# A change to a kernel

A Trainium2 kernel in raw Bass. Each change is traced through the code before it is run; then its result is given, and at the end why.

## The inputs

From the reference program:

~~~python
kernel_name = 'mk_gnn_preln_d1_gnn_r8_954763'
_drawn_inputs = setup_inputs
def setup_inputs(seed: int=0):
    np.random.seed(seed)
    _w = jnp.asarray
    def _rec_inputs():
        import jax
        import jax.numpy as jnp
        _gk = jax.random.key(seed)
        x = -0.000202 + 1 * jax.random.normal(jax.random.fold_in(_gk, 1), (12500, 128), jnp.float32)
        src = jax.random.randint(jax.random.fold_in(_gk, 2), (400000,), 0, 12500, jnp.int32)
        dst = jax.random.randint(jax.random.fold_in(_gk, 3), (400000,), 0, 12500, jnp.int32)
        _o = jnp.argsort(dst, stable=True)
        src = src[_o]
        dst = dst[_o]
        return (x, src, dst)
    x, src, dst = _rec_inputs()
    def _L0_gnn_setup():
        import jax, jax.numpy as jnp
        import numpy as np
        N_NODES = 6250
        N_EDGES = 100000
        DIM = 128
        BN_EPS = 1e-05
        key = jax.random.key(seed)
        ks = jax.random.split(key, 12)
        d = DIM
        s = 1.0 / np.sqrt(d)
        x = jax.random.normal(ks[0], (N_NODES, d), dtype=jnp.float32)
        edge_index = jax.random.randint(ks[1], (2, N_EDGES), 0, N_NODES, dtype=jnp.int64)
        W_msg = jax.random.uniform(ks[2], (d, d), jnp.float32, -s, s)
        b_msg = jax.random.uniform(ks[3], (d,), jnp.float32, -s, s)
        sa = 1.0 / np.sqrt(2 * d)
        W_att = jax.random.uniform(ks[4], (2 * d, 1), jnp.float32, -sa, sa)
        b_att = jax.random.uniform(ks[5], (1,), jnp.float32, -sa, sa)
        W_ih = jax.random.uniform(ks[6], (3 * d, d), jnp.float32, -s, s)
        b_ih = jax.random.uniform(ks[7], (3 * d,), jnp.float32, -s, s)
        W_hh = jax.random.uniform(ks[8], (3 * d, d), jnp.float32, -s, s)
        b_hh = jax.random.uniform(ks[9], (3 * d,), jnp.float32, -s, s)
        gamma = jnp.ones((d,), jnp.float32)
        beta = jnp.zeros((d,), jnp.float32)
        return {'x': x, 'edge_index': edge_index, 'W_msg': W_msg, 'b_msg': b_msg, 'W_att': W_att, 'b_att': b_att, 'W_ih': W_ih, 'b_ih': b_ih, 'W_hh': W_hh, 'b_hh': b_hh, 'gamma': gamma, 'beta': beta}
    _L0_gnn_all = _L0_gnn_setup()
    _L0_gnn_in = {k: v for k, v in _L0_gnn_all.items() if k in ('W_msg', 'b_msg', 'W_att', 'b_att', 'W_ih', 'b_ih', 'W_hh', 'b_hh', 'gamma', 'beta')}
    del _L0_gnn_all
    return {'x': x, 'src': src, 'dst': dst, 'L0_gnn_W_msg': _L0_gnn_in['W_msg'], 'L0_gnn_b_msg': _L0_gnn_in['b_msg'], 'L0_gnn_W_att': _L0_gnn_in['W_att'], 'L0_gnn_b_att': _L0_gnn_in['b_att'], 'L0_gnn_W_ih': _L0_gnn_in['W_ih'], 'L0_gnn_b_ih': _L0_gnn_in['b_ih'], 'L0_gnn_W_hh': _L0_gnn_in['W_hh'], 'L0_gnn_b_hh': _L0_gnn_in['b_hh'], 'L0_gnn_gamma': _L0_gnn_in['gamma'], 'L0_gnn_beta': _L0_gnn_in['beta']}
def setup_inputs(seed=0):
    import zlib
    import numpy as np
    out = dict(_drawn_inputs(seed))
    spreads = {'L0_gnn_gamma': (1.0, 0.2), 'L0_gnn_beta': (0.0, 0.1)}
    factors = {'L0_gnn_b_ih': 4.688, 'L0_gnn_b_hh': 4.889}
    for name, (base, spread) in spreads.items():
        noise = np.random.default_rng([zlib.crc32(name.encode()), seed]).standard_normal(out[name].shape)
        drawn = base * np.exp(spread * noise) if base else spread * noise
        out[name] = jnp.asarray(drawn.astype(out[name].dtype))
    for name, factor in factors.items():
        out[name] = (out[name] * factor).astype(out[name].dtype)
    return out
~~~

## The kernel

This version passes the check below. Parts that the changes do not touch are left out, as marked.

~~~python
from contextlib import ExitStack
import concourse.bass as bass
from concourse import mybir
F32 = mybir.dt.float32
BF16 = mybir.dt.bfloat16
I32 = mybir.dt.int32
U32 = mybir.dt.uint32
ALU = mybir.AluOpType
ACT = mybir.ActivationFunctionType
AX_X = mybir.AxisListType.X
ENGINE = mybir.EngineType
P = 128
CHUNK = 512
TPC = CHUNK // P
EPS = 1e-5
BLOCKS = 51
UNITS = BLOCKS + 1
STEPS_U = 40
SET = 40
GROUP = 10
GROUPS_S = SET // GROUP
SPARSE = 1520
SETS = SPARSE // SET
GROUPS = SPARSE // GROUP
LAST_TILES = 10
WIN = 64
PAIR = 2
PAIRS_B = P // PAIR
BATCH = 8
BEATS = PAIRS_B // BATCH
PER_BEAT = STEPS_U // BEATS
PARTS = 36
PARTS_AT = 3
DENSE_AT = 7
SET_LAG = 2
GRU_AT = (2, 10, 18, 26, 33)
RZ_AT = (8, 16, 23, 32, 39)
U_AT = (10, 18, 25, 34, 40)
N_AT = (13, 21, 28, 37, 43)
NEW_AT = (15, 23, 30, 39, 45)
NEW_BACK_AT = 22
ROWS_RING = 10
GATES_RING = 8
GATES_EARLY = 8
ZEROED = 384
STEP = 128
BOUNDED = "node ids: 0 to the number of nodes by their definition, then held at the first dense node"
def first_tile(u):
    return (SPARSE - LAST_TILES) * u // BLOCKS if u <= BLOCKS else SPARSE
def tiles_before(u, s):
    n = first_tile(u + 1) - first_tile(u)
    return first_tile(u) + (min(s, n) if u == BLOCKS else s * n // STEPS_U)
def tile_at(u, s):
    t = tiles_before(u, s)
    return t if tiles_before(u, s + 1) > t else None
def groups_before(u, s):
    if u == BLOCKS and s > LAST_TILES + SET_LAG:
        return GROUPS
    return GROUPS_S * (max(0, tiles_before(u, s) - SET_LAG) // SET)
def scattered_at(t):
    k, i = t // SET, t % SET
    if k == 0 or i > 3:
        return (t,)
    return ((), (), (t - 2, t - 1), (t - 1, t))[i]
def groups_needed(j):
    return min(GROUPS, 16 * (j // 5) + (6, 9, 12, 15, 18)[j % 5])
def gru_jobs(steps):
    jobs, at, gathered = [], {}, 0
    for u in range(UNITS):
        for slot, s in enumerate(GRU_AT):
            if slot in ((4,) if u == BLOCKS else (1, 3)):
                continue
            ready = sum(1 for j in range(gathered, steps) if groups_needed(j) <= groups_before(u, s))
            if slot == 0 and u >= 2:
                job = ("dense", u - 2)
            elif slot and ready >= (2 if slot == 2 and u < BLOCKS else 1):
                job = ("gather", gathered)
                gathered += 1
            else:
                continue
            at[u, slot] = len(jobs)
            jobs.append(job)
    jobs.append(("dense", BLOCKS - 1))
    jobs += [("gather", j) for j in range(gathered, steps)]
    return jobs, at
def dense_at(u, s):
    return (u + 1, s - DENSE_AT) if s >= DENSE_AT else (u, s + STEPS_U - DENSE_AT)
def slices_of(part, total):
    return range(part * total // PARTS, (part + 1) * total // PARTS)
def up(n, m):
    return -(-n // m) * m
def tiles_of(width):
    return [(j, min(P, width - j * P)) for j in range(-(-width // P))]
def wait_reuse(engine, semaphore, times):
    if not (isinstance(times, int) and times <= 0):
        engine.wait_ge(semaphore, times)
def gnn_program(nc, x, src, dst, W_msg, b_msg, W_att, b_att, W_ih, b_ih, W_hh, b_hh, gamma, beta, out):
    NODES, D = x.shape
    EDGES = src.shape[0]
    assert D == P and EDGES % P == 0
    TILES = EDGES // P
    ROW = D + 1
    WIDE = D + 2
    HI = -(-NODES // P)
    CHUNKS = -(-NODES // CHUNK)
    LAST = NODES - (CHUNKS - 1) * CHUNK
    D0 = NODES - BLOCKS * P
    GEDGES = GROUP * P
    GROWS = GROUPS // 2
    STEPS = -(-D0 // STEP)
    LAST_STEP = D0 - (STEPS - 1) * STEP
    KEYS = 2 * HI
    QCOLS = -(-BLOCKS * PAIRS_B // P)
    QHALF = -(-QCOLS // 2)
    HALVES = (range(0, QHALF), range(QHALF, QCOLS))
    TURNS = -(-QHALF // 4)
    TURNED = 12 + 2 * TURNS
    ALL_TURNED = TURNED + 2 * TURNS
    QTILES = QCOLS * P
    COARSE = next(r for r in range(P, 0, -1) if TILES % r == 0)
    FINE = TILES // COARSE
    JOBS, JOB_AT = gru_jobs(STEPS)
    B_FIRST = up(D0 + P, CHUNK) // P
# ... lines 124 to 128 left out
    table = nc.dram_tensor("node_table", (NODES, ROW), F32, kind="Internal").ap()
    hT_dram = nc.dram_tensor("hT_spill", (P, NODES), F32, kind="Internal").ap()
    b_dram = nc.dram_tensor("dst_scores", (HI * P,), F32, kind="Internal").ap()
    idx_dram = nc.dram_tensor("sparse_src", (P, SPARSE), U32, kind="Internal").ap()
    rel_dram = nc.dram_tensor("sparse_dst", (P, SPARSE), F32, kind="Internal").ap()
    lo_dram = nc.dram_tensor("dense_lo", (P, QTILES), BF16, kind="Internal").ap()
    key_dram = nc.dram_tensor("dense_key", (P, 2 * QTILES), BF16, kind="Internal").ap()
    hn_dram = nc.dram_tensor("dense_new", (P, BLOCKS * P), F32, kind="Internal").ap()
    slow_agg = nc.dram_tensor("slow_agg", (NODES, D), F32, kind="Internal").ap()
    b_row = b_dram.rearrange("(o n) -> o n", o=1)
    b_col = b_dram.rearrange("(n o) -> n o", o=1)
    def width_of(c):
        return LAST if c == CHUNKS - 1 else CHUNK
    with ExitStack() as ctx:
        def sb(name, shape, dt=F32):
            return ctx.enter_context(nc.sbuf_tensor(name, shape, dt))
        def sem(name):
            return ctx.enter_context(nc.semaphore(name))
        def sems(name, n):
            return [sem(f"{name}{i}") for i in range(n)]
        AGG_W = up(D0 + WIN, 4)
        A_W = HI * P
        A1_AT, A0_AT = AGG_W, AGG_W + A_W
        M_AT = A0_AT + A_W
        big = sb("big", [P, M_AT + HI * WIDE])
        def part(at, width, rows=P):
            return big[0:rows, at:at + width]
        agg = part(0, AGG_W)
        LN_AT, KEY_AT = (A0_AT, A1_AT) if BLOCKS % 2 else (A1_AT, A0_AT)
# ... lines 158 to 160 left out
        def place(width, rows=P):
            spot[0] += width
            return part(spot[0] - width, width, rows)
# ... lines 164 to 203 left out
        X_AT = up(NODES, P)
        x_again = part(X_AT, HI * P).rearrange("p (t d) -> p t d", d=P)
        X_EARLY = (A0_AT - X_AT) // CHUNK
        X_DMAS = CHUNKS - 1 + len(tiles_of(LAST))
# ... lines 208 to 223 left out
        s_h = place(P)
        ones_end = place(P)
        ident_end = place(P)
        small = sb("small", [P, 12])
        eps, b_rz, gamma_c, beta_c = small[:, 0:1], small[:, 1:3], small[:, 3:4], small[:, 4:5]
        bad_row, bn_mv, bn = small[:, 5:6], small[:, 6:8], small[:, 8:12]
        ones = sb("ones", [P, P])[:, :]
        ident = sb("ident", [P, P])[:, :]
        lane = sb("lane", [P, WIN])
        lane_lo = sb("lane_lo", [P, P, 2], BF16)
        lane_key = sb("lane_key", [P, KEYS], BF16)
        gates = sb("gates", [P, 6, P])
        b_gates = sb("b_gates", [P, 6])
        group_at = sb("group_at", [1, GROUPS], I32)
        bad = sb("bad", [P, 6])
        bad_all = sb("bad_all", [1, 1], I32)
        set_idx = sb("set_idx", [P, 2, SET], U32)
        set_rel = sb("set_rel", [P, 2, SET])
        set_lo = sb("set_lo", [P, 2, PAIRS_B], BF16)
        set_key = sb("set_key", [P, 2, 2 * PAIRS_B], BF16)
        set_score = sb("set_score", [P, 2, P])
        set_win = sb("set_win", [P, 2, GROUPS_S, WIN])
        row_ring = sb("row_ring", [P, ROWS_RING, ROW])
        gate_ring = sb("gate_ring", [P, GATES_RING, WIN])
        lo_hot = sb("lo_hot", [P, 2, BATCH // 2, P, 2], BF16)
        key_hot = sb("key_hot", [P, 2, BATCH, HI, 2], BF16)
        h_blk = sb("h_blk", [P, 2, P])
        n_blk = sb("n_blk", [P, P])
        z_blk = sb("z_blk", [P, P])
        agg_blk = sb("agg_blk", [P, P])
        bn_all = sb("bn_all", [P, BLOCKS + STEPS, 6])
        ps = ctx.enter_context(nc.psum_tensor("ps", [P, 8, 512], F32))
        AM_BANK, SP_BANK, LANE_BANK, GRU_BANK = 4, 5, 6, 7
        def ps_rows(b, j):
            return ps[:, 2 + 2 * b + j // 2, (j % 2) * 256:(j % 2) * 256 + WIDE]
        def ps_pairs(q, j):
            return ps[:, 2 * (q % 2) + j // 2, (j % 2) * 256:(j % 2) * 256 + KEYS].rearrange("p (h w) -> p h w", w=2)
        def ps_quad(q):
            return ps[:, 2 * (q % 2):2 * (q % 2) + 2, :].rearrange("p b (t k) -> p (b t) k", t=2)[:, :, 0:KEYS].rearrange(
                "p t (h w) -> p h t w", w=2)
        def ps_window(g):
            return ps[:, SP_BANK, (g % GROUPS_S) * WIN:(g % GROUPS_S + 1) * WIN]
        ps_lane_lo = ps[:, LANE_BANK, 0:P]
        ps_lane_key = ps[:, LANE_BANK, P:P + HI]
        def turn_bank(e):
            return 6 + e % 2 if e < 11 else e % 2 if e < TURNED else (AM_BANK, GRU_BANK)[e % 2]
        def gru_sums(w):
            return [ps[:, GRU_BANK, g * P:g * P + w] for g in range(4)]
        table_consts = sem("table_consts")
        gru_consts = sem("gru_consts")
        ones_made = sem("ones_made")
        consts_made = sem("consts_made")
# ... lines 276 to 310 left out
        bad_summed = sem("bad_summed")
        bad_known = sem("bad_known")
        bases_made = sem("bases_made")
        b_rz_made = sem("b_rz_made")
        agg_zeroed = sem("agg_zeroed")
        set_loaded = sems("set_loaded", 2)
        keys_loaded = sems("keys_loaded", 2)
        score_loaded = sems("score_loaded", 2)
        lanes_kept = sem("lanes_kept")
        gathered = sems("gathered", ROWS_RING)
        gates_ready = sem("gates_ready")
        masks_ready = sem("masks_ready")
        tiles_summed = sem("tiles_summed")
        groups_added = sem("groups_added")
        hots_ready = sem("hots_ready")
        pairs_built = sem("pairs_built")
        pairs_kept = sem("pairs_kept")
        gates_dense = sem("gates_dense")
        block_parts = sem("block_parts")
# ... lines 330 to 372 left out
        def if_slow(eng, engine):
            eng.wait_ge(bad_known, 1)
            _, (total,) = nc.values_load_multi_w_load_instructions(
                bad_all[0:1, 0:1], engines=[engine], min_val=0, max_val=EDGES,
                skip_runtime_bounds_check_because="a count of windows: 0 to their number")
            register = eng.alloc_register(f"slow_{engine.name}")
            eng.reg_mov(register, total)
            return eng.If_ne(register, 0)
        def group_bases(first, n, engine):
            _, values = nc.values_load_multi_w_load_instructions(
                group_at[0:1, bass.ds(first, n)], engines=[engine], min_val=0, max_val=D0,
                skip_runtime_bounds_check_because=BOUNDED)
            return list(values)
        def set_ready(engine, k):
            engine.wait_ge(set_loaded[k % 2], 16 * (2 + GROUPS_S) * (k // 2 + 1))
        def keys_ready(engine, b):
            engine.wait_ge(keys_loaded[b % 2], 32 * (b // 2 + 1))
        def nodes_of(k):
            kind, i = JOBS[k]
            return (D0 + i * P, P) if kind == "dense" else (i * STEP, min(STEP, D0 - i * STEP))
        def entry_of(k):
            kind, i = JOBS[k]
            return i if kind == "dense" else BLOCKS + i
        def new_at(k):
            kind, i = JOBS[k]
            at, w = nodes_of(k)
            return h_blk[:, k % 2, :] if kind == "dense" and i < BLOCKS - 2 else part(at, w)
        def job_at(u, s, steps):
            for slot, step in enumerate(steps):
                v = u - (step // STEPS_U)
                if s == step % STEPS_U and (v, slot) in JOB_AT:
                    return JOB_AT[v, slot]
            return None
        def all_slow_tiles(eng, slow_tile):
            slow_tile(0, 0)
            slow_tile(0, 1)
            with eng.Fori(1, TILES // 2) as q:
                slow_tile(q, 0)
                slow_tile(q, 1)
            slow_tile(TILES // 2, 0)
        block = ctx.enter_context(nc.Block())
        @block.sync
        def _(sp):
            def load_x(c):
                wait_reuse(sp, z_done, c - 3)
                if width_of(c) == CHUNK:
                    sp.dma_start(xbuf[:, c % 4, :, :], x[c * CHUNK:(c + 1) * CHUNK, :].rearrange("(t p) d -> p t d", p=P)
                                 ).then_inc(x_loaded[c % 4], 16)
                else:
                    for j, n in tiles_of(LAST):
                        sp.dma_start(xbuf[0:n, c % 4, j, :], x[c * CHUNK + j * P:c * CHUNK + j * P + n, :]
                                     ).then_inc(x_loaded[c % 4], 16)
            def store_h(c):
                sp.wait_ge(h_done, c + 1)
                sp.dma_start(hT_dram[:, c * CHUNK:c * CHUNK + width_of(c)], hbuf[:, c % 2, 0:width_of(c)]
                             ).then_inc(h_stored[c % 2], 16)
            def store_rows(c):
                sp.wait_ge(rows_done, c + 1)
                if width_of(c) == CHUNK:
                    sp.dma_start(table[c * CHUNK:(c + 1) * CHUNK, :].rearrange("(t p) d -> p t d", p=P),
                                 m_all[:, c * TPC:(c + 1) * TPC, 0:ROW]).then_inc(table_stored, 16)
                else:
                    for j, n in tiles_of(LAST):
                        sp.dma_start(table[c * CHUNK + j * P:c * CHUNK + j * P + n, :],
                                     m_all[0:n, c * TPC + j, 0:ROW]).then_inc(table_stored, 16)
            def store_scores(half):
                rows = (slice(0, B_FIRST), slice(B_FIRST, HI))[half]
                sp.wait_ge(edges_kept, 11 + half)
                sp.dma_start(b_dram.rearrange("(h p) -> h p", p=P)[rows, :], b_turned[half]
                             ).then_inc(scores_stored[half], 16)
            def store_dense(half):
                q = HALVES[half]
                sp.wait_ge(edges_kept, (TURNED, ALL_TURNED)[half])
                sp.dma_start(lo_dram[:, q[0] * P:(q[-1] + 1) * P], lo_out[half].bitcast(BF16)[:, 0:len(q) * P]
                             ).then_inc(dense_stored[half], 16)
                sp.dma_start(key_dram[:, 2 * q[0] * P:2 * (q[-1] + 1) * P], key_out[half].bitcast(BF16)[:, 0:2 * len(q) * P]
                             ).then_inc(dense_stored[half], 16)
            def load_set(k):
                sp.dma_start(set_idx[:, k % 2, :], idx_dram[:, k * SET:(k + 1) * SET]).then_inc(set_loaded[k % 2], 16)
                sp.dma_start(set_rel[:, k % 2, :], rel_dram[:, k * SET:(k + 1) * SET]).then_inc(set_loaded[k % 2], 16)
                for g, base in enumerate(group_bases(k * GROUPS_S, GROUPS_S, ENGINE.SP)):
                    sp.dma_start(set_win[:, k % 2, g, :], b_row[:, bass.ds(base, WIN)].broadcast_to((P, WIN))
                                 ).then_inc(set_loaded[k % 2], 16)
            def load_keys(b):
                sp.dma_start(set_lo[:, b % 2, :], lo_dram[:, b * PAIRS_B:(b + 1) * PAIRS_B]).then_inc(keys_loaded[b % 2], 16)
                sp.dma_start(set_key[:, b % 2, :], key_dram[:, 2 * b * PAIRS_B:2 * (b + 1) * PAIRS_B]
                             ).then_inc(keys_loaded[b % 2], 16)
            def load_score(b):
                sp.dma_start(set_score[:, b % 2, :], b_row[:, D0 + b * P:D0 + (b + 1) * P].broadcast_to((P, P))
                             ).then_inc(score_loaded[b % 2], 16)
            def load_h(k):
                at, w = nodes_of(k)
                sp.dma_start(h_blk[:, k % 2, 0:w], hT_dram[:, at:at + w]).then_inc(h_loaded[k % 2], 16)
            def after_new(k):
                kind, b = JOBS[k]
                sp.wait_ge(new_done, k + 1)
                if kind == "dense" and b < BLOCKS - 2:
                    sp.dma_start(hn_dram[:, b * P:(b + 1) * P], h_blk[:, k % 2, :]).then_inc(new_stored, 16)
                    sp.wait_ge(new_stored, 16 * (b + 1))
                if k + 2 < len(JOBS):
                    load_h(k + 2)
# ... lines 474 to 516 left out
            def x_rows(c):
                return x[c * CHUNK:(c + 1) * CHUNK, :].rearrange("(p t) d -> p t d", t=TPC)
            def load_x_again(c):
                if width_of(c) == CHUNK:
                    sp.dma_start(x_again[:, c * TPC:(c + 1) * TPC, :], x_rows(c)).then_inc(x_back, 16)
                else:
                    for j, n in tiles_of(LAST):
                        sp.dma_start(x_again[0:n, c * TPC + j, :], x[c * CHUNK + j * P:c * CHUNK + j * P + n, :]
                                     ).then_inc(x_back, 16)
            def free_part(b, end):
                h = -(-(end - (LN_AT, KEY_AT)[b % 2]) // P)
                return next(i for i in range(PARTS) if slices_of(i, HI).stop >= h)
            def x_parts(b, s):
                chunks = range(X_EARLY) if b == BLOCKS - 2 else range(X_EARLY, CHUNKS)
                return [c for c in chunks if free_part(b, X_AT + (c + 1) * CHUNK) + PARTS_AT == s]
            for u in range(UNITS):
# ... lines 533 to 538 left out
                for s in range(STEPS_U):
                    t = tile_at(u, s)
                    if t is not None and t % SET == 0 and t and t // SET + 1 < SETS:
                        sp.wait_ge(tiles_summed, t)
                        load_set(t // SET + 1)
                    k = job_at(u, s, NEW_AT)
                    if k is not None:
                        after_new(k)
                    if u == BLOCKS - 1 and s == NEW_BACK_AT:
                        sp.wait_ge(block_parts, PARTS * (BLOCKS - 2) + free_part(BLOCKS - 2, D0 + (BLOCKS - 2) * P) + 1)
                        sp.dma_start(part(D0 + P, (BLOCKS - 3) * P), hn_dram[:, P:(BLOCKS - 2) * P]).then_inc(new_back, 16)
                    for c in x_parts(u - 1, s) if u >= BLOCKS - 1 else ():
                        sp.wait_ge(block_parts, PARTS * (u - 1) + s - PARTS_AT + 1)
                        load_x_again(c)
                    if u == BLOCKS and s == LAST_TILES + SET_LAG + 1:
                        sp.wait_ge(groups_added, GROUPS)
                        sp.dma_start(part(D0, P), hn_dram[:, 0:P]).then_inc(new_back, 16)
            with if_slow(sp, ENGINE.SP):
                sp.wait_ge(new_back, 32)
                sp.wait_ge(new_done, len(JOBS))
                sp.wait_ge(slow_zeroed, 1)
                for t in range(HI):
                    n = min(P, NODES - t * P)
                    sp.dma_start(slow_agg[t * P:t * P + n, :], s_zero[0:n, :]).then_inc(slow_cleared, 16)
                sp.wait_ge(slow_cleared, 16 * HI)
                def slow_tile(q, par):
                    t = 2 * q + par
                    wait_reuse(sp, slow_scattered[1 - par], (q + par) * 16)
                    sp.sem_inc(waits_passed, 1)
                    sp.dma_start(s_edge_i[:, 0:1], src[bass.ds(t * P, P)].rearrange("(e o) -> e o", o=1)
                                 ).then_inc(slow_src[par], 16)
                    sp.dma_start(s_edge_i[:, 1:2], dst[bass.ds(t * P, P)].rearrange("(e o) -> e o", o=1)
                                 ).then_inc(slow_dst[par], 16)
                    sp.dma_start(s_dstrow_i, dst[bass.ds(t * P, P)].rearrange("(o e) -> o e", o=1).broadcast_to((P, P))
                                 ).then_inc(slow_dsts[par], 16)
# ... lines 574 to 576 left out
                def slow_step(k, at, w, dense):
                    wait_reuse(sp, slow_new, k)
                    sp.sem_inc(waits_passed, 1)
                    if dense is not None:
                        wait_reuse(sp, slow_stored, dense * 16)
                        sp.sem_inc(waits_passed, 1)
                    sp.dma_start(s_nodes[0:w, :], slow_agg[bass.ds(at, w), :]).then_inc(slow_nodes, 16)
                    sp.dma_start(s_h[:, 0:w], hT_dram[:, bass.ds(at, w)]).then_inc(slow_nodes, 16)
                    if dense is not None:
                        sp.wait_ge(slow_new, k + 1)
                        sp.sem_inc(waits_passed, 1)
                        sp.dma_start(hn_dram[:, bass.ds(dense * P, P)], s_h).then_inc(slow_stored, 16)
# ... lines 589 to 607 left out
            sp.wait_ge(o_stored, 16 * (CHUNKS - 1 + len(tiles_of(LAST))))
        @block.gpsimd
        def _(pool):
            nc.gpsimd.memset(ones, 1.0).then_inc(ones_made, 1)
            nc.gpsimd.memset(eps[:, :], EPS).then_inc(consts_made, 1)
            nc.gpsimd.memset(b_table[:, D:ROW], 0.0).then_inc(consts_made, 1)
            nc.gpsimd.memset(bad[:, :], 0.0).then_inc(consts_made, 1)
            nc.gpsimd.iota(q_at, [[PAIR * P, QCOLS]], base=D0, channel_multiplier=PAIR,
                           allow_small_or_imprecise_dtypes=True).then_inc(consts_made, 1)
            nc.gpsimd.iota(lane[:, :], [[1, WIN]], base=0, channel_multiplier=0,
                           allow_small_or_imprecise_dtypes=True).then_inc(consts_made, 1)
            nc.gpsimd.iota(lane_lo[:, :, :], [[1, P], [0, 2]], base=0, channel_multiplier=0,
                           allow_small_or_imprecise_dtypes=True).then_inc(consts_made, 1)
            nc.gpsimd.iota(lane_key[:, :], [[1, KEYS]], base=0, channel_multiplier=0,
                           allow_small_or_imprecise_dtypes=True).then_inc(consts_made, 1)
            nc.gpsimd.memset(m_all[:, HI - 1, :], 0.0).then_inc(consts_made, 1)
            nc.gpsimd.memset(agg[:, 0:ZEROED], 0.0).then_inc(consts_made, 1)
            pool.wait_ge(ones_made, 1)
            nc.gpsimd.affine_select(out=ident, in_=ones, compare_op=ALU.is_equal, fill=0.0, base=0,
                                    pattern=[[1, P]], channel_multiplier=-1).then_inc(consts_made, 1)
            nc.gpsimd.memset(row_next, float(NODES)).then_inc(q_line_made, 1)
            nc.gpsimd.iota(starts[:, FINE:FINE + 1], [[0, 1]], base=0, channel_multiplier=FINE,
                           allow_small_or_imprecise_dtypes=True).then_inc(q_line_made, 1)
            nc.gpsimd.iota(q_line, [[PAIR, QCOLS * P]], base=D0, channel_multiplier=0,
                           allow_small_or_imprecise_dtypes=True).then_inc(q_line_made, 1)
            def found(c):
                return bass.IndirectOffsetOnAxis(ap=q_idx.bitcast(U32)[:, c:c + 1], axis=0)
            def half_of(buffers, half, width):
                n = len(HALVES[half])
                return buffers[half].bitcast(I32)[:, 0:n * width].rearrange("p (c e) -> p c e", e=width)
            by_tile = dst.rearrange("(t e) -> t e", e=P)
            for half in range(2):
                rows = half_of(wins, half, P)
                pool.wait_ge(tiles_found, half + 1)
                for i, c in enumerate(HALVES[half]):
                    nc.gpsimd.indirect_dma_start(rows[:, i, :], None, by_tile, found(c)).then_inc(tile_gathered[half], 16)
            for half in range(2):
                pool.wait_ge(tile_gathered[half], 16 * len(HALVES[half]))
# ... lines 646 to 651 left out
            for t in range(SPARSE):
                if t % SET == 0:
                    set_ready(pool, t // SET)
                wait_reuse(pool, tiles_summed, t + 1 - ROWS_RING)
                nc.gpsimd.indirect_dma_start(
                    row_ring[:, t % ROWS_RING, :], None, table,
                    bass.IndirectOffsetOnAxis(ap=set_idx[:, t // SET % 2, t % SET:t % SET + 1], axis=0)
                ).then_inc(gathered[t % ROWS_RING], 16)
            pool.wait_ge(block_parts, PARTS * BLOCKS)
            nc.gpsimd.memset(ones_end, 1.0).then_inc(ident_made, 1)
            pool.wait_ge(ident_made, 1)
            nc.gpsimd.affine_select(out=ident_end, in_=ones_end, compare_op=ALU.is_equal, fill=0.0, base=0,
                                    pattern=[[1, P]], channel_multiplier=-1).then_inc(ident_made, 1)
            with if_slow(pool, ENGINE.Pool):
                pool.wait_ge(slow_cleared, 16 * HI)
                def slow_tile(q, par):
                    def edge(i):
                        return bass.IndirectOffsetOnAxis(ap=s_idx[:, i:i + 1], axis=0)
                    pool.wait_ge(slow_idx, 2 * q + (par + 1))
                    pool.sem_inc(waits_passed, 1)
                    nc.gpsimd.indirect_dma_start(s_row, None, table, edge(0)).then_inc(slow_rows[par], 16)
                    nc.gpsimd.indirect_dma_start(s_score, None, b_col, edge(1)).then_inc(slow_scores[par], 16)
                    nc.gpsimd.indirect_dma_start(s_agg, None, slow_agg, edge(1)).then_inc(slow_aggs[par], 16)
                    pool.wait_ge(slow_made, 2 * q + (par + 1))
                    pool.sem_inc(waits_passed, 1)
                    nc.gpsimd.indirect_dma_start(slow_agg, edge(1), s_new, None).then_inc(slow_scattered[par], 16)
                all_slow_tiles(pool, slow_tile)
        @block.scalar
        def _(act):
# ... lines 681 to 704 left out
            def cast_lo(half):
                act.wait_ge(lo_made, half + 1)
                cols = slice(0, len(HALVES[half]) * P)
                nc.scalar.copy(near[half][:, cols], near[half].bitcast(I32)[:, cols]).then_inc(lo_cast, 1)
# ... lines 709 to 760 left out
            def gate(t):
                wait_reuse(act, tiles_summed, t + 1 - GATES_RING)
                if t % SET == 0:
                    set_ready(act, t // SET)
                act.wait_ge(gathered[t % ROWS_RING], 16 * (t // ROWS_RING + 1))
                nc.scalar.activation(gate_ring[:, t % GATES_RING, :], set_win[:, t // SET % 2, t % SET // GROUP, :], ACT.Sigmoid,
                                     bias=row_ring[:, t % ROWS_RING, D:ROW]).then_inc(gates_ready, 1)
            def dense_gate(b, h):
                return nc.scalar.activation(a_buf[b % 2][:, h, :], set_score[:, b % 2, :], ACT.Sigmoid, bias=m_all[:, h, D:ROW])
            def gru_rz(k, w):
                act.wait_ge(gru_summed, k + 1)
                wait_reuse(act, new_done, k)
                nc.scalar.activation(n_blk[:, 0:w], gru_sums(w)[0], ACT.Sigmoid, bias=b_rz[:, 0:1])
                nc.scalar.activation(z_blk[:, 0:w], gru_sums(w)[1], ACT.Sigmoid, bias=b_rz[:, 1:2]).then_inc(rz_done, 1)
            def gru_n(k, w):
                act.wait_ge(u_done, k + 1)
                nc.scalar.activation(n_blk[:, 0:w], n_blk[:, 0:w], ACT.Tanh, bias=b_gates[:, 2:3]).then_inc(n_done, 1)
# ... lines 778 to 820 left out
                def slow_tile(q, par):
                    act.wait_ge(slow_rows[par], q * 16 + 16)
                    act.wait_ge(slow_scores[par], q * 16 + 16)
                    nc.scalar.activation(s_att, s_row[:, D:ROW], ACT.Sigmoid, bias=s_score).then_inc(slow_att, 1)
                all_slow_tiles(act, slow_tile)
                def slow_step(k, w):
                    act.wait_ge(slow_sums, k + 1)
                    nc.scalar.activation(n_blk[:, 0:w], gru_sums(w)[0], ACT.Sigmoid, bias=b_rz[:, 0:1])
                    nc.scalar.activation(z_blk[:, 0:w], gru_sums(w)[1], ACT.Sigmoid, bias=b_rz[:, 1:2]
                                         ).then_inc(slow_rz, 1)
                    act.wait_ge(slow_u, k + 1)
                    nc.scalar.activation(n_blk[:, 0:w], n_blk[:, 0:w], ACT.Tanh, bias=b_gates[:, 2:3]).then_inc(slow_n, 1)
# ... lines 833 to 848 left out
        def _(dve):
            made = [0]
            def link(ins):
                made[0] += 1
                ins.then_inc(line, 1)
                dve.wait_ge(line, made[0])
            def at(row, width):
                return row.unsqueeze(2).broadcast_to((P, row.shape[1], width))
            def cols_of(half):
                return slice(HALVES[half][0], HALVES[half][-1] + 1)
            def grid(buffer, half, width):
                n = len(HALVES[half])
                return buffer[:, 0:n * width].rearrange("p (c e) -> p c e", e=width)
            def find_starts():
                dve.wait_ge(starts_loaded, 64)
                dve.wait_ge(q_line_made, 3)
                nc.vector.tensor_copy(starts[:, 0:FINE], dst_tiles.rearrange("r (f e) -> r f e", e=P)[:, :, 0])
                link(nc.vector.tensor_copy(row_first, dst_tiles[:, 0:1]))
                nc.vector.memset(row_first[0:1, :], -1.0)
                link(nc.vector.tensor_copy(row_next[0:COARSE - 1, :], next_i[0:COARSE - 1, :]))
            def count_below(half, rows, width):
                cols, below = cols_of(half), grid(cmps, half, width)
                link(nc.vector.tensor_tensor(below, grid(rows.bitcast(I32), half, width), at(q_at[:, cols], width), ALU.is_lt))
                link(nc.vector.tensor_reduce(q_cnt[:, cols], below, AX_X, ALU.add))
                return cols
# ... lines 874 to 887 left out
            def find_firsts(half):
                dve.wait_ge(tile_gathered[half], 16 * len(HALVES[half]))
                cols = count_below(half, wins[half], P)
                link(nc.vector.scalar_tensor_tensor(out=q_first[:, cols], in0=q_tile[:, cols], scalar=float(P),
                                                    in1=q_cnt[:, cols], op0=ALU.mult, op1=ALU.add))
                nc.vector.tensor_scalar(q_idx.bitcast(U32)[:, cols], q_first[:, cols], float(EDGES - P), None, ALU.min
                                        ).then_inc(firsts_found, 1)
            def make_keys(half):
# ... lines 896 to 911 left out
                nc.vector.scalar_tensor_tensor(out=window, in0=window, scalar=200.0, in1=cmps[:, 0:n],
                                               op0=ALU.mult, op1=ALU.add).then_inc(key_made, 1)
                dve.wait_ge(key_made, half + 1)
            def sparse_windows():
# ... lines 916 to 993 left out
            dve.wait_ge(gru_consts, 16 * 10)
            nc.vector.tensor_tensor(b_rz[:, :], b_gates[:, 0:2], b_gates[:, 3:5], ALU.add).then_inc(b_rz_made, 1)
            make_keys(0)
            make_keys(1)
            dve.wait_ge(line, made[0])
            nc.vector.tensor_reduce(bad_row[:, :], bad[:, :], AX_X, ALU.add).then_inc(bad_counted, 1)
            def lo_hots(b, batch):
                first = batch * BATCH
                nc.vector.tensor_tensor(
                    lo_hot[:, batch % 2, :, :, :], ps_lane_lo.bitcast(BF16).rearrange("p (l w) -> p l w", w=2).unsqueeze(1).broadcast_to(
                        (P, BATCH // 2, P, 2)),
                    set_lo[:, b % 2, first:first + BATCH].rearrange("p (j w) -> p j w", w=2).unsqueeze(2).broadcast_to(
                        (P, BATCH // 2, P, 2)), ALU.is_equal)
            def key_hots(b, batch):
                first = 2 * batch * BATCH
                nc.vector.tensor_tensor(
                    key_hot[:, batch % 2, :, :, :],
                    ps_lane_key.bitcast(BF16).rearrange("p (h w) -> p h w", w=2).unsqueeze(1).broadcast_to(
                        (P, BATCH, HI, 2)),
                    set_key[:, b % 2, first:first + 2 * BATCH].rearrange("p (j w) -> p j w", w=2).unsqueeze(2).broadcast_to(
                        (P, BATCH, HI, 2)), ALU.is_equal).then_inc(hots_ready, 1)
            def next_batch(u, beat):
                b, batch = (u, beat + 1) if beat + 1 < BEATS else (u + 1, 0)
                return (b, batch) if b < BLOCKS else None
            def mask(t):
                dve.wait_ge(gates_ready, t + 1)
                hot = gate_ring[:, t % GATES_RING, :]
                nc.vector.scalar_tensor_tensor(out=hot, in0=lane[:, :], scalar=set_rel[:, t // SET % 2, t % SET:t % SET + 1],
                                               in1=hot, op0=ALU.is_equal, op1=ALU.mult).then_inc(masks_ready, 1)
            def add_group(g, base):
                if g % GROUPS_S == 0:
                    dve.wait_ge(tiles_summed, (g // GROUPS_S + 1) * SET)
                wait_reuse(dve, groups_added, g)
                window = agg[:, bass.ds(base, WIN)]
                nc.vector.tensor_tensor(window, ps_window(g), window, ALU.add).then_inc(groups_added, 1)
            def set_bases(k):
                return group_bases(k * GROUPS_S, GROUPS_S, ENGINE.DVE)
            def add_set(k, bases):
                for i, base in enumerate(bases):
                    add_group(k * GROUPS_S + i, base)
            def keep_pairs(b, q):
                if q == 0:
                    dve.wait_ge(gates_dense, b + 1)
                dve.wait_ge(pairs_built, b * (2 * BEATS) + (q + 1))
                a = a_buf[b % 2][:, :, q * BATCH:(q + 1) * BATCH].rearrange("p h (t w) -> p h t w", w=2)
                nc.vector.tensor_tensor(a, ps_quad(q), a, ALU.mult).then_inc(pairs_kept, 1)
            def keep_block(b):
                dve.wait_ge(block_parts, b * PARTS + PARTS)
                if ("dense", b - 1) in JOBS:
                    dve.wait_ge(gru_summed, JOBS.index(("dense", b - 1)) + 1)
                nc.vector.tensor_copy(agg_blk[:, :], ps[:, AM_BANK, 0:P]).then_inc(block_kept, 1)
            def gru_u(k, w):
                dve.wait_ge(rz_done, k + 1)
                t = n_blk[:, 0:w]
                nc.vector.scalar_tensor_tensor(out=t, in0=gru_sums(w)[3], scalar=b_gates[:, 5:6], in1=t,
                                               op0=ALU.add, op1=ALU.mult).then_inc(gru_line, 1)
                dve.wait_ge(gru_line, k * 4 + 1)
                nc.vector.tensor_tensor(t, gru_sums(w)[2], t, ALU.add).then_inc(u_done, 1)
            def gru_new(k, w, new, entry):
                dve.wait_ge(n_done, k + 1)
                h = h_blk[:, k % 2, 0:w]
                nc.vector.tensor_tensor(h, h, n_blk[:, 0:w], ALU.subtract).then_inc(gru_line, 1)
                dve.wait_ge(gru_line, k * 4 + 2)
                nc.vector.tensor_tensor(h, z_blk[:, 0:w], h, ALU.mult).then_inc(gru_line, 1)
                dve.wait_ge(gru_line, k * 4 + 3)
                nc.vector.tensor_tensor(new, n_blk[:, 0:w], h, ALU.add).then_inc(gru_line, 1)
                dve.wait_ge(gru_line, k * 4 + 4)
                nc.vector.bn_stats(bn_all[:, entry, :], new).then_inc(new_done, 1)
            dve.wait_ge(edges_kept, 11)
            nc.vector.tensor_copy(ps_lane_lo, lane_lo[:, :, :].rearrange("p l w -> p (l w)").bitcast(F32))
            nc.vector.tensor_copy(ps_lane_key, lane_key[:, :].bitcast(F32)).then_inc(lanes_kept, 1)
            keys_ready(dve, 0)
            dve.wait_ge(lanes_kept, 1)
            lo_hots(0, 0)
            key_hots(0, 0)
            bases = ()
            for u in range(UNITS):
                builds = u < BLOCKS
                for s in range(STEPS_U):
                    beat, i = s // PER_BEAT, s % PER_BEAT
                    t = tile_at(u, s)
                    if t is not None:
                        if t % SET == 0:
                            set_ready(dve, t // SET)
                        if t % SET == SET_LAG - 1 and t > SET:
                            add_set(t // SET - 1, bases)
                        mask(t)
                    if u == BLOCKS and s == LAST_TILES + SET_LAG:
                        add_set(SETS - 1, bases)
                    if s == 1 and u > 1:
                        keep_block(u - 2)
                    if i == 1 and beat and builds:
                        keep_pairs(u, 2 * beat - 1)
                    if s == 1 and u:
                        keep_pairs(u - 1, 2 * BEATS - 1)
                    if builds and i in (2, 3) and next_batch(u, beat):
                        b, batch = next_batch(u, beat)
                        if i == 2:
# ... lines 1092 to 1125 left out
            with if_slow(dve, ENGINE.DVE):
                nc.vector.memset(s_zero, 0.0).then_inc(slow_zeroed, 1)
                def slow_tile(q, par):
# ... lines 1129 to 1140 left out
                    dve.wait_ge(slow_aggs[par], q * 16 + 16)
                    nc.vector.tensor_tensor(s_new, ps[:, SP_BANK, 0:P], s_agg, ALU.add).then_inc(slow_made, 1)
                all_slow_tiles(dve, slow_tile)
                def slow_step(k, w, new, entry):
                    dve.wait_ge(slow_turned, k + 1)
                    nc.vector.tensor_copy(agg_blk[:, 0:w], ps[:, SP_BANK, 0:w]).then_inc(slow_kept, 1)
                    dve.wait_ge(slow_rz, k + 1)
                    t = n_blk[:, 0:w]
                    nc.vector.scalar_tensor_tensor(out=t, in0=gru_sums(w)[3], scalar=b_gates[:, 5:6], in1=t,
                                                   op0=ALU.add, op1=ALU.mult).then_inc(slow_line, 1)
                    dve.wait_ge(slow_line, k * 4 + (TILES + 1))
                    nc.vector.tensor_tensor(t, gru_sums(w)[2], t, ALU.add).then_inc(slow_u, 1)
                    dve.wait_ge(slow_n, k + 1)
                    nc.vector.tensor_tensor(s_h[:, 0:w], s_h[:, 0:w], t, ALU.subtract).then_inc(slow_line, 1)
                    dve.wait_ge(slow_line, k * 4 + (TILES + 2))
                    nc.vector.tensor_tensor(s_h[:, 0:w], z_blk[:, 0:w], s_h[:, 0:w], ALU.mult).then_inc(slow_line, 1)
                    dve.wait_ge(slow_line, k * 4 + (TILES + 3))
                    nc.vector.tensor_tensor(new, t, s_h[:, 0:w], ALU.add).then_inc(slow_line, 1)
                    dve.wait_ge(slow_line, k * 4 + (TILES + 4))
                    nc.vector.bn_stats(bn_all[:, bass.ds(entry, 1), :].rearrange("p o s -> p (o s)"), new
# ... lines 1161 to 1191 left out
        def _(pe):
# ... lines 1193 to 1221 left out
            def read_starts(half):
                pe.wait_ge(tile_hots, half + 1)
                for i in range(len(HALVES[half])):
                    last = nc.tensor.matmul(ps[:, 6 + half, i * (FINE + 1):(i + 1) * (FINE + 1)],
                                            near[half][0:COARSE, i * P:(i + 1) * P], starts, start=True, stop=True)
                last.then_inc(starts_read, 1)
# ... lines 1228 to 1253 left out
                    turn_edges(10)
            for e in range(11, TURNED):
                turn_edges(e)
            pe.wait_ge(b_rz_made, 1)
            pe.wait_ge(edges_kept, TURNED)
            def scatter(t):
                g = t // GROUP
                pe.wait_ge(masks_ready, t + 1)
                if t % SET == 0:
                    wait_reuse(pe, groups_added, g)
                nc.tensor.matmul(ps_window(g), row_ring[:, t % ROWS_RING, 0:D],
                                 gate_ring[:, t % GATES_RING, :], start=t % GROUP == 0, stop=t % GROUP == GROUP - 1
                                 ).then_inc(tiles_summed, 1)
            def build(b, q):
                batch = q // 2
                pe.wait_ge(hots_ready, b * BEATS + batch + 1)
                wait_reuse(pe, pairs_kept, b * (2 * BEATS) + (q - 1))
                for j in range(4):
                    t = 4 * (q % 2) + j
                    last = nc.tensor.matmul(ps_pairs(q, j), lo_hot[:, batch % 2, t // 2, :, t % 2], key_hot[:, batch % 2, t, :, :],
                                            start=True, stop=True)
                last.then_inc(pairs_built, 1)
            def block_part(b, h):
                return nc.tensor.matmul(ps[:, AM_BANK, 0:P], m_all[:, h, 0:D], a_buf[b % 2][:, h, :],
                                        start=h == 0, stop=h == HI - 1)
            def gru_sum(total, w, a, h):
                *rz_sums, i_n, h_n = total
                for g, both in enumerate(rz_sums):
                    nc.tensor.matmul(both, gates[:, 3 + g, :], h, start=True, stop=False)
                    nc.tensor.matmul(both, gates[:, g, :], a, start=False, stop=True)
                nc.tensor.matmul(h_n, gates[:, 5, :], h, start=True, stop=True)
                return nc.tensor.matmul(i_n, gates[:, 2, :], a, start=True, stop=True)
            def gru(k):
                kind, i = JOBS[k]
                at, w = nodes_of(k)
                pe.wait_ge(h_loaded[k % 2], 16 * (k // 2 + 1))
                wait_reuse(pe, u_done, k)
                if kind == "dense":
                    pe.wait_ge(block_kept, i + 1)
                    a = agg_blk[:, :]
                else:
                    pe.wait_ge(groups_added, groups_needed(i))
                    a = agg[:, at:at + w]
                gru_sum(gru_sums(w), w, a, h_blk[:, k % 2, 0:w]).then_inc(gru_summed, 1)
# ... lines 1298 to 1324 left out
            with if_slow(pe, ENGINE.PE):
                def slow_tile(q, par):
                    pe.wait_ge(slow_msg, 2 * q + (par + 1))
                    nc.tensor.matmul(ps[:, SP_BANK, 0:P], s_same, s_msg, start=True, stop=True).then_inc(slow_summed, 1)
                all_slow_tiles(pe, slow_tile)
                def slow_step(k, w):
                    pe.wait_ge(slow_nodes, 32 * k + 32)
                    nc.tensor.transpose(ps[:, SP_BANK, 0:w], s_nodes[0:w, :], ident_end[0:w, 0:w]).then_inc(slow_turned, 1)
                    pe.wait_ge(slow_kept, k + 1)
                    gru_sum(gru_sums(w), w, agg_blk[:, 0:w], s_h[:, 0:w]).then_inc(slow_sums, 1)
# ... lines 1335 to 1350 left out
_INS = ['x', 'src', 'dst', 'L0_gnn_W_msg', 'L0_gnn_b_msg', 'L0_gnn_W_att', 'L0_gnn_b_att', 'L0_gnn_W_ih',
        'L0_gnn_b_ih', 'L0_gnn_W_hh', 'L0_gnn_b_hh', 'L0_gnn_gamma', 'L0_gnn_beta']
def kernel(**inputs):
# ... lines 1354 to 1359 left out
    for name in _INS:
        a = _np.ascontiguousarray(inputs[name])
        arrays[f"in_{name}_dram"] = a
        args.append(nc.dram_tensor(f"in_{name}_dram", a.shape, _mybir.dt.from_np(a.dtype), kind="ExternalInput").ap())
    shape = inputs['x'].shape
    args.append(nc.dram_tensor("out_0_dram", shape, _mybir.dt.float32, kind="ExternalOutput").ap())
# ... lines 1366 to 1369 left out
~~~

## The check

Each version is built for the chip and then run in the instruction-level simulator with its race detector on. The run must end, and the outputs must be finite and agree with the reference within bounds. A version can fail by a data race, a semaphore race, a deadlock, NaN or inf, wrong values, a read of memory that it has not written, or a refusal by the build. The simulator fills memory that was never written with NaN and refuses most reads of bytes that still belong to an earlier tile.

## Change 1, to the kernel above

~~~diff
--- before.py
+++ after.py
@@ -33,6 +33,7 @@
 PARTS_AT = 3
 DENSE_AT = 7
 SET_LAG = 2
+ADDED_LAG = SET_LAG + GROUPS_S
 GRU_AT = (2, 10, 18, 26, 33)
 RZ_AT = (8, 16, 23, 32, 39)
 U_AT = (10, 18, 25, 34, 40)
@@ -54,14 +55,14 @@
     t = tiles_before(u, s)
     return t if tiles_before(u, s + 1) > t else None
 def groups_before(u, s):
-    if u == BLOCKS and s > LAST_TILES + SET_LAG:
+    if u == BLOCKS and s > LAST_TILES + ADDED_LAG:
         return GROUPS
-    return GROUPS_S * (max(0, tiles_before(u, s) - SET_LAG) // SET)
+    return GROUPS_S * (max(0, tiles_before(u, s) - ADDED_LAG) // SET)
 def scattered_at(t):
     k, i = t // SET, t % SET
-    if k == 0 or i > 3:
+    if k == 0 or i > 1:
         return (t,)
-    return ((), (), (t - 2, t - 1), (t - 1, t))[i]
+    return ((), (t - 1, t))[i]
 def groups_needed(j):
     return min(GROUPS, 16 * (j // 5) + (6, 9, 12, 15, 18)[j % 5])
 def gru_jobs(steps):
@@ -230,8 +231,10 @@
         ones = sb("ones", [P, P])[:, :]
         ident = sb("ident", [P, P])[:, :]
         lane = sb("lane", [P, WIN])
-        lane_lo = sb("lane_lo", [P, P, 2], BF16)
-        lane_key = sb("lane_key", [P, KEYS], BF16)
+        lanes = sb("lanes", [P, GROUPS_S * WIN])
+        lane_lo = lanes[:, 0:P].bitcast(BF16).rearrange("p (l w) -> p l w", w=2)
+        lane_key = lanes[:, P:P + HI].bitcast(BF16)
+        set_sums = lanes[:, :].rearrange("p (g n) -> p g n", n=WIN)
         gates = sb("gates", [P, 6, P])
         b_gates = sb("b_gates", [P, 6])
         group_at = sb("group_at", [1, GROUPS], I32)
@@ -263,6 +266,7 @@
                 "p t (h w) -> p h t w", w=2)
         def ps_window(g):
             return ps[:, SP_BANK, (g % GROUPS_S) * WIN:(g % GROUPS_S + 1) * WIN]
+        ps_lanes = ps[:, LANE_BANK, 0:P + HI]
         ps_lane_lo = ps[:, LANE_BANK, 0:P]
         ps_lane_key = ps[:, LANE_BANK, P:P + HI]
         def turn_bank(e):
@@ -317,6 +321,7 @@
         keys_loaded = sems("keys_loaded", 2)
         score_loaded = sems("score_loaded", 2)
         lanes_kept = sem("lanes_kept")
+        sums_kept = sem("sums_kept")
         gathered = sems("gathered", ROWS_RING)
         gates_ready = sem("gates_ready")
         masks_ready = sem("masks_ready")
@@ -550,7 +555,7 @@
                     for c in x_parts(u - 1, s) if u >= BLOCKS - 1 else ():
                         sp.wait_ge(block_parts, PARTS * (u - 1) + s - PARTS_AT + 1)
                         load_x_again(c)
-                    if u == BLOCKS and s == LAST_TILES + SET_LAG + 1:
+                    if u == BLOCKS and s == LAST_TILES + ADDED_LAG + 1:
                         sp.wait_ge(groups_added, GROUPS)
                         sp.dma_start(part(D0, P), hn_dram[:, 0:P]).then_inc(new_back, 16)
             with if_slow(sp, ENGINE.SP):
@@ -616,9 +621,9 @@
                            allow_small_or_imprecise_dtypes=True).then_inc(consts_made, 1)
             nc.gpsimd.iota(lane[:, :], [[1, WIN]], base=0, channel_multiplier=0,
                            allow_small_or_imprecise_dtypes=True).then_inc(consts_made, 1)
-            nc.gpsimd.iota(lane_lo[:, :, :], [[1, P], [0, 2]], base=0, channel_multiplier=0,
+            nc.gpsimd.iota(lane_lo, [[1, P], [0, 2]], base=0, channel_multiplier=0,
                            allow_small_or_imprecise_dtypes=True).then_inc(consts_made, 1)
-            nc.gpsimd.iota(lane_key[:, :], [[1, KEYS]], base=0, channel_multiplier=0,
+            nc.gpsimd.iota(lane_key, [[1, KEYS]], base=0, channel_multiplier=0,
                            allow_small_or_imprecise_dtypes=True).then_inc(consts_made, 1)
             nc.gpsimd.memset(m_all[:, HI - 1, :], 0.0).then_inc(consts_made, 1)
             nc.gpsimd.memset(agg[:, 0:ZEROED], 0.0).then_inc(consts_made, 1)
@@ -1021,16 +1026,16 @@
                 nc.vector.scalar_tensor_tensor(out=hot, in0=lane[:, :], scalar=set_rel[:, t // SET % 2, t % SET:t % SET + 1],
                                                in1=hot, op0=ALU.is_equal, op1=ALU.mult).then_inc(masks_ready, 1)
             def add_group(g, base):
-                if g % GROUPS_S == 0:
-                    dve.wait_ge(tiles_summed, (g // GROUPS_S + 1) * SET)
+                dve.wait_ge(sums_kept, g // GROUPS_S + 1)
                 wait_reuse(dve, groups_added, g)
                 window = agg[:, bass.ds(base, WIN)]
-                nc.vector.tensor_tensor(window, ps_window(g), window, ALU.add).then_inc(groups_added, 1)
+                nc.vector.tensor_tensor(window, set_sums[:, g % GROUPS_S, :], window, ALU.add).then_inc(groups_added, 1)
             def set_bases(k):
                 return group_bases(k * GROUPS_S, GROUPS_S, ENGINE.DVE)
-            def add_set(k, bases):
-                for i, base in enumerate(bases):
-                    add_group(k * GROUPS_S + i, base)
+            def keep_set(k):
+                dve.wait_ge(tiles_summed, (k + 1) * SET)
+                wait_reuse(dve, groups_added, k * GROUPS_S)
+                nc.vector.tensor_copy(lanes[:, :], ps[:, SP_BANK, 0:GROUPS_S * WIN]).then_inc(sums_kept, 1)
             def keep_pairs(b, q):
                 if q == 0:
                     dve.wait_ge(gates_dense, b + 1)
@@ -1060,8 +1065,7 @@
                 dve.wait_ge(gru_line, k * 4 + 4)
                 nc.vector.bn_stats(bn_all[:, entry, :], new).then_inc(new_done, 1)
             dve.wait_ge(edges_kept, 11)
-            nc.vector.tensor_copy(ps_lane_lo, lane_lo[:, :, :].rearrange("p l w -> p (l w)").bitcast(F32))
-            nc.vector.tensor_copy(ps_lane_key, lane_key[:, :].bitcast(F32)).then_inc(lanes_kept, 1)
+            nc.vector.tensor_copy(ps_lanes, lanes[:, 0:P + HI]).then_inc(lanes_kept, 1)
             keys_ready(dve, 0)
             dve.wait_ge(lanes_kept, 1)
             lo_hots(0, 0)
@@ -1076,10 +1080,15 @@
                         if t % SET == 0:
                             set_ready(dve, t // SET)
                         if t % SET == SET_LAG - 1 and t > SET:
-                            add_set(t // SET - 1, bases)
+                            keep_set(t // SET - 1)
                         mask(t)
+                        if t > SET and SET_LAG <= t % SET < ADDED_LAG:
+                            i = t % SET - SET_LAG
+                            add_group((t // SET - 1) * GROUPS_S + i, bases[i])
                     if u == BLOCKS and s == LAST_TILES + SET_LAG:
-                        add_set(SETS - 1, bases)
+                        keep_set(SETS - 1)
+                        for i, base in enumerate(bases):
+                            add_group((SETS - 1) * GROUPS_S + i, base)
                     if s == 1 and u > 1:
                         keep_block(u - 2)
                     if i == 1 and beat and builds:
@@ -1260,7 +1269,7 @@
                 g = t // GROUP
                 pe.wait_ge(masks_ready, t + 1)
                 if t % SET == 0:
-                    wait_reuse(pe, groups_added, g)
+                    wait_reuse(pe, sums_kept, t // SET)
                 nc.tensor.matmul(ps_window(g), row_ring[:, t % ROWS_RING, 0:D],
                                  gate_ring[:, t % GATES_RING, :], start=t % GROUP == 0, stop=t % GROUP == GROUP - 1
                                  ).then_inc(tiles_summed, 1)
~~~

### Trace

1. The hunks, in order.
- `ADDED_LAG = SET_LAG + GROUPS_S` is 2 + 4 = 6.
- `groups_before` uses 6 in place of 2. `scattered_at` returns nothing at i = 0 and two tiles at i = 1.
- `lanes` [P, 256] F32 replaces `lane_lo` and `lane_key`, which become views. `set_sums` views the same bytes.
- `ps_lanes` covers columns 0:226 of LANE_BANK (bank 6).
- New semaphore `sums_kept`.
- SP: the last `new_back` load moves from s = 13 to s = 17 of u = 51.
- Pool: both iotas write the views.
- DVE: `add_group` reads `set_sums`. `keep_set` copies bank 5 into `lanes`. `add_set` is gone.
- DVE: one copy fills `ps_lanes`.
- DVE main loop: `keep_set` at t % 40 == 1, then one `add_group` at each of t % 40 = 2..5, with `i` as the group number. At the end there is `for i, base in enumerate(bases)`.
- PE: `scatter` waits on `sums_kept` in place of `groups_added`.

2. Shapes and space. NODES = 12500, so HI = 98, KEYS = 196 and P + HI = 226, which is at most 256. `lane_key` is 98 words seen as 196 bf16. `lane_lo` is 128 words seen as 256 bf16. The old pair took 512 + 392 = 904 bytes and `lanes` takes 1024, a growth of 120 bytes. The fp32 copy into bank 6 is 904 bytes inside a 2 KiB bank and moves whole 4-byte words, which is what the Trainium skill's PSUM page asks of VectorE.

3. Can `keep_set` destroy the lane constants before they are read? The copy into `ps_lanes` increments `lanes_kept`, and `dve.wait_ge(lanes_kept, 1)` precedes the whole loop. `lo_hots` and `key_hots` read the PSUM copy. The first `keep_set` comes at t = 41. Closed by that wait.

4. The set handover. At t = 41 DVE waits `tiles_summed` >= 40, then copies bank 5 and raises `sums_kept` to 1. `scatter(40)` waits `sums_kept` >= 1, and `scattered_at(40)` is empty while `scattered_at(41)` is (40, 41), so it is issued at t = 41. `keep_set(0)` stands before `mask(41)` and needs only tiles 0..39. No cycle. The next `keep_set(1)` waits `groups_added` >= 4 before overwriting `lanes`, and each `add_group` waits `sums_kept` >= k + 1. Both directions are ordered. The last set goes at s = 12 of u = 51, after tile 1519 at s = 9; its sums and adds are in order too.

5. Job counts. The adds for one set finish at t % 40 = 5. `groups_before` counts the set only when `tiles_before` - 6 reaches a multiple of 40, so t = 45 has already been handled. At u = 51, s > 16 comes after the adds at s = 12. The lag is consistent. Where `bases` is refilled is not printed; nothing rests on it here.

6. The loop variable. The step opens with `beat, i = s // PER_BEAT, s % PER_BEAT`. BEATS is 64 // 8 = 8 and PER_BEAT is 40 // 8 = 5. The new code assigns `i = t % SET - SET_LAG` in the same function body, and later in the same step come `if i == 1 and beat and builds:` and `if builds and i in (2, 3) and next_batch(u, beat):`. The old enumeration lived inside `add_set`, with an `i` of its own. Does the new one collide? It is a plain Python local of the same name, so the later tests see the group number.

7. First trips by hand. first_tile(1) = 1510 // 51 = 29 and first_tile(2) = 59, so n = 30 and tiles_before(1, s) = 29 + 30s // 40.
- s = 17: t = 41, i stays 2, giving the first half of the hot work for batch 4.
- s = 18: t = 42, the true i is 3, overwritten with 0. The `i in (2, 3)` branch is skipped, so batch 4's second half is not issued there.
- s = 19: t = 43, the true i is 4, overwritten with 1. With beat = 3, `keep_pairs(u, 2 * beat - 1)` runs as keep_pairs(1, 5).
- s = 20: no tile.
- s = 21: t = 44, the true i is 1, overwritten with 2. keep_pairs(1, 7) is not run.
- s = 22: t = 45, the true i is 2, overwritten with 3.

So keep_pairs(1, 5) runs twice: at s = 16 (true i = 1, t = 41 not yet reached) and at s = 19.

8. What orders the second keep_pairs(1, 5)? It waits `pairs_built` >= 1 * 16 + 6 = 22, already met. It reads `ps_quad(5)`, which is 2 * (5 % 2) = 2, so banks 2 and 3. The next writer of those banks is build(1, 7), also odd. That waits `hots_ready` >= 8 + 3 + 1 = 12 and `pairs_kept` >= 16 + 6 = 22. The first keep_pairs(1, 5) supplies the 22nd keep. `hots_ready` 12 comes from batch 3's key_hots at s = 13. Both are met before DVE reaches s = 19, so PE may be writing banks 2 and 3 while DVE reads them.

9. Could another wait order the two? For DVE to be after build(1,7), it would need `pairs_built` >= 24 or a count that a later PE instruction raises. Its printed waits near there are `tiles_summed` >= 40 in `keep_set(0)`, `gates_ready` in `mask(43)`, and `sums_kept` and `groups_added` in `add_group`. `gate(43)` asks for `tiles_summed` >= 36. Tile 39 belongs to s = 14, and batch 4's reuse of hot slot 0 concerns batch 2, that is builds 4 and 5. For the reverse, build(1, 7) would need a count that the second keep or a later DVE instruction supplies, and 22 is reached by the first. Neither direction is ordered by printed lines. The placement of even keeps and the PE interleaving are left out, but an even keep of quad 6 asks for only 23. The Trainium skill's PSUM page says TensorE writing and VectorE reading one bank and quadrant together is a collision that the chip does not arbitrate.

10. What would follow if execution went on? The second multiply applies quad 5 or 7 to `a_buf` entries already kept, quad 7 stays unmasked, and batch 4 is built from stale key one-hots, giving wrong aggregates. Count of `hots_ready`: one lost at s = 18; s = 22 (forced 3) and s = 23 (true 3, as t = 46 gives 6, not below 6) restore it. `pairs_kept` gains one at s = 19 and loses one at s = 21, and loses another if the even keep sits at i == 4, a line not printed. A shortage over 37 sets could end in a hang, but later than s = 19 of u = 1: build(1, 8) needs `pairs_kept` 23, which the duplicate supplies, and `hots_ready` 13, which s = 22 supplies.

11. Weighing. The lag arithmetic, the `lanes` reuse and the `sums_kept` handshake hold. The overwritten `i` is certain on every schedule and first shows at u = 1, s = 18 and 19. The first access it breaks is the repeated keep_pairs(1, 5) against build(1, 7) on banks 2 and 3, which nothing printed orders. Wrong values and a possible hang rank behind it. The forecast is a data race, with a hang the next likeliest report.

Verdict before the run: it fails with a data race (chance of passing: 3 in 100).

### Result

The version failed with a data race.

~~~text
PsumBankConflict: PSUM bank conflict (core 0): DVE READ(ps) and the earlier PE WRITE(ps) both use PSUM bank 2, partitions 0-31, and nothing orders them: the earlier instruction is PE instruction #497 and engine DVE is only synchronized with PE instructions through #483.
Prior Instruction I-31411 :  PE Matmult out=[dt.float32@ps_set+1280:[[4096, 128], [1, 196]]] in=[dt.bfloat16@key_hot_set+2548:[[3136, 128], [1, 196]], dt.bfloat16@lo_hot_set+1537:[[2048, 128], [2, 128]]] start_tensor_calc=True stop_tensor_calc=True tile_size=(128, 128) tile_position=(0, 0) 
Current Instruction I-21714 : DVE TensorTensor wait:S[pairs_built]>=22 out=[dt.float32@big_set+6076:[[43864, 128], [128, 98], [1, 8]]] in=[dt.float32@ps_set+1024:[[4096, 128], [2, 98], [256, 4], [1, 2]], dt.float32@big_set+6076:[[43864, 128], [128, 98], [1, 8]]] op=AluOpType.mult  update:S[pairs_kept]++1
~~~

## Trying a fix

Steps 6 to 8 found it: `i = t % SET - SET_LAG` replaces the beat's `i`, so keep_pairs(1, 5), the DVE read waiting `pairs_built`>=22, repeats against PE #497 in bank 2, while DVE knows PE only through #483. The group number needs its own name; the closing `enumerate` has the same slip.

~~~diff
--- before.py
+++ after.py
@@ -1084,10 +1084,10 @@
                         mask(t)
                         if t > SET and SET_LAG <= t % SET < ADDED_LAG:
-                            i = t % SET - SET_LAG
-                            add_group((t // SET - 1) * GROUPS_S + i, bases[i])
+                            part_g = t % SET - SET_LAG
+                            add_group((t // SET - 1) * GROUPS_S + part_g, bases[part_g])
                     if u == BLOCKS and s == LAST_TILES + SET_LAG:
                         keep_set(SETS - 1)
-                        for i, base in enumerate(bases):
-                            add_group((SETS - 1) * GROUPS_S + i, base)
+                        for part_g, base in enumerate(bases):
+                            add_group((SETS - 1) * GROUPS_S + part_g, base)
                     if s == 1 and u > 1:
                         keep_block(u - 2)
~~~

With `i` left as `s % PER_BEAT`, each odd keep runs once and both halves of every hot batch are issued, so the bank handover has its old order and counts. The patch adds no wait and no memory. The remaining risk is the left-out refill of `bases`: it must not fall between t % 40 = 1 and 5, since the adds now read it that late. The set handover and job lag otherwise recount correctly. Chance of passing: 85 in 100.

The patched version passed the check.

With the names kept apart, the printed code keeps each odd quad once, and the check finds no conflict; the patched version was not run on a chip. It cures the fault, adds no wait and gives up neither an overlap nor a part of the change. The closing `enumerate` rename was not run alone and is not proven needed. The forecast's remark on where `bases` is refilled was a guess at left-out lines.

## Why change 1 failed

The deciding rule comes from the message: two engines may not use one PSUM bank and partitions with nothing ordering them. A wait on a count already reached gives a repeated instruction no order against writes that come after that count, and the first keep has already raised `pairs_kept` to the count that lets `build(1, 7)` write the banks.

Before the change, `add_set` had its own local `i`, so the schedule's `i` survived the step.

A chip would be harmed. The Trainium skill's PSUM page says such a collision raises an error and returns wrong data, and the skipped and repeated steps corrupt values whatever the timing.

The trace in hindsight. Steps 6 to 9 decided it, and they hold. Step 9 reasoned past left-out DVE lines, among them the even keeps; the message settles that doubt by stating how far DVE was synchronized with PE. Step 10's even keep at i == 4 was marked as unprinted. Step 5 is wrong that nothing rests on where `bases` is refilled: the moved adds read `bases` at t % 40 = 2 to 5, so the refill for the next set must come after them. That line is not printed, and only the pass of the patched version speaks for it.

Step 10's second fault, batch 4 built from stale key one-hots because s = 18 skips `key_hots`, is absent from the patched version, as is the skipped `keep_pairs(1, 7)`. The later hang it names was never reached in a run.

To carry over. When inlining a helper's loop into a long unrolled schedule body, check each name the new lines assign against names that the same step tests further down, and trace one step where both are live.
